# Rescheduling the score-maxima matmuls across the pieces, with some of them interleaved into the query projection on the tensor engine

A Trainium2 kernel in raw Bass, reviewed for correctness before it was run.

## The reference

~~~python
import numpy as np
import jax
import jax.numpy as jnp
def _softmax(x, axis=-1):
    return jax.nn.softmax(x, axis=axis)
def _gelu(x):
    return jax.nn.gelu(x, approximate=True)
def _silu(x):
    return jax.nn.silu(x)
def _sigmoid(x):
    return jax.nn.sigmoid(x)
def _layernorm(x, axis=-1, eps=1e-05):
    m = jnp.mean(x, axis=axis, keepdims=True)
    v = jnp.var(x, axis=axis, keepdims=True)
    return (x - m) / jnp.sqrt(v + eps)
def _scatter_add(tgt, idx, src, axis=0):
    return tgt.at[idx].add(src)
def _segment_sum(src, seg, n):
    return jax.ops.segment_sum(src, seg, n)
kernel_name = 'mk_xattn_seq_d2_seqx_r4_cb2633'
def setup_inputs(seed: int=0):
    np.random.seed(seed)
    _w = jnp.asarray
    def _rec_inputs():
        import jax
        import jax.numpy as jnp
        _rk = jax.random.key(seed)
        x = 7.22e-05 + 1 * jax.random.normal(jax.random.fold_in(_rk, 1), (32, 112, 512), jnp.float32)
        _lenS = 112 - jax.random.randint(jax.random.fold_in(_rk, 7), (32,), 0, max(1, 112 // 4) + 1, jnp.int32)
        _lenS2 = 375 - jax.random.randint(jax.random.fold_in(_rk, 8), (32,), 0, max(1, 375 // 4) + 1, jnp.int32)
        _ctx_2048P = jax.random.normal(jax.random.fold_in(_rk, 11), (32, 16, 512), jnp.float32)
        _ctx_2048c = jax.random.dirichlet(jax.random.fold_in(_rk, 511), 0.3 * jnp.ones((16,), jnp.float32), (32, 375))
        _ctx_2048t = jnp.einsum('bsk,bkd->bsd', _ctx_2048c, _ctx_2048P)
        _ctx_2048t = _ctx_2048t * jax.lax.rsqrt(jnp.mean(jnp.square(_ctx_2048t)) + 1e-12) * 0.953939
        ctx_2048 = 4.13588e-05 + 0.999923 * (_ctx_2048t + 0.3 * jax.random.normal(jax.random.fold_in(_rk, 611), (32, 375, 512), jnp.float32))
        _validS = jnp.arange(112)[None, :] < _lenS[:, None]
        _validS2 = jnp.arange(375)[None, :] < _lenS2[:, None]
        _causal = jnp.tril(jnp.ones((112, 112), dtype=bool))
        mask_Bx1xSxS2_ff0 = jnp.where(jnp.ones((32, 1, 112, 375), dtype=bool), 0.0, -1000000000.0).astype(jnp.float32)
        return (x, ctx_2048, mask_Bx1xSxS2_ff0)
    x, ctx_2048, mask_Bx1xSxS2_ff0 = _rec_inputs()
    def _L0_xattn_setup():
        import jax, jax.numpy as jnp
        import numpy as np
        H = 512
        NH = 32
        KVH = 8
        HD = H // NH
        GROUPS = NH // KVH
        EPS = 1e-06
        B, L, S = (4, 256, 256)
        def _gqa_forward(hidden_state, encoder_hidden_state, encoder_attention_mask, Wq, bq, Wk, bk, Wv, bv, Wo, bo, gamma, beta):
            b, l, _ = hidden_state.shape
            s = encoder_hidden_state.shape[1]
            q = hidden_state @ Wq + bq
            k = encoder_hidden_state @ Wk + bk
            v = encoder_hidden_state @ Wv + bv
            q = q.reshape(b, l, KVH, GROUPS, HD).transpose(0, 2, 3, 1, 4)
            k = k.reshape(b, s, KVH, HD).transpose(0, 2, 1, 3)
            v = v.reshape(b, s, KVH, HD).transpose(0, 2, 1, 3)
            scale = 1.0 / jnp.sqrt(jnp.asarray(HD, q.dtype))
            scores = jnp.einsum('bkgld,bksd->bkgls', q, k) * scale
            scores = scores + encoder_attention_mask[:, :, None, :, :]
            attn = jax.nn.softmax(scores, axis=-1)
            out = jnp.einsum('bkgls,bksd->bkgld', attn, v)
            out = out.transpose(0, 3, 1, 2, 4).reshape(b, l, H)
            out = out @ Wo + bo
            x = out + hidden_state
            mu = jnp.mean(x, axis=-1, keepdims=True)
            var = jnp.var(x, axis=-1, keepdims=True)
            return (x - mu) * jax.lax.rsqrt(var + EPS) * gamma + beta
        key = jax.random.key(seed)
        ks = jax.random.split(key, 12)
        sd = 0.02
        return {'hidden_state': jax.random.normal(ks[0], (B, L, H), jnp.float32), 'encoder_hidden_state': jax.random.normal(ks[1], (B, S, H), jnp.float32), 'encoder_attention_mask': jnp.zeros((B, 1, L, S), jnp.float32), 'Wq': jax.random.normal(ks[2], (H, H), jnp.float32) * sd, 'bq': jnp.zeros((H,), jnp.float32), 'Wk': jax.random.normal(ks[3], (H, KVH * HD), jnp.float32) * sd, 'bk': jnp.zeros((KVH * HD,), jnp.float32), 'Wv': jax.random.normal(ks[4], (H, KVH * HD), jnp.float32) * sd, 'bv': jnp.zeros((KVH * HD,), jnp.float32), 'Wo': jax.random.normal(ks[5], (H, H), jnp.float32) * sd, 'bo': jnp.zeros((H,), jnp.float32), 'gamma': jnp.ones((H,), jnp.float32), 'beta': jnp.zeros((H,), jnp.float32)}
    _L0_xattn_all = _L0_xattn_setup()
    _L0_xattn_in = {k: v for k, v in _L0_xattn_all.items() if k in ('Wq', 'bq', 'Wk', 'bk', 'Wv', 'bv', 'Wo', 'bo', 'gamma', 'beta')}
    del _L0_xattn_all
    def _L1_xattn_setup():
        import jax, jax.numpy as jnp
        import numpy as np
        H = 512
        NH = 32
        KVH = 8
        HD = H // NH
        GROUPS = NH // KVH
        EPS = 1e-06
        B, L, S = (4, 256, 256)
        def _gqa_forward(hidden_state, encoder_hidden_state, encoder_attention_mask, Wq, bq, Wk, bk, Wv, bv, Wo, bo, gamma, beta):
            b, l, _ = hidden_state.shape
            s = encoder_hidden_state.shape[1]
            q = hidden_state @ Wq + bq
            k = encoder_hidden_state @ Wk + bk
            v = encoder_hidden_state @ Wv + bv
            q = q.reshape(b, l, KVH, GROUPS, HD).transpose(0, 2, 3, 1, 4)
            k = k.reshape(b, s, KVH, HD).transpose(0, 2, 1, 3)
            v = v.reshape(b, s, KVH, HD).transpose(0, 2, 1, 3)
            scale = 1.0 / jnp.sqrt(jnp.asarray(HD, q.dtype))
            scores = jnp.einsum('bkgld,bksd->bkgls', q, k) * scale
            scores = scores + encoder_attention_mask[:, :, None, :, :]
            attn = jax.nn.softmax(scores, axis=-1)
            out = jnp.einsum('bkgls,bksd->bkgld', attn, v)
            out = out.transpose(0, 3, 1, 2, 4).reshape(b, l, H)
            out = out @ Wo + bo
            x = out + hidden_state
            mu = jnp.mean(x, axis=-1, keepdims=True)
            var = jnp.var(x, axis=-1, keepdims=True)
            return (x - mu) * jax.lax.rsqrt(var + EPS) * gamma + beta
        key = jax.random.key(seed)
        ks = jax.random.split(key, 12)
        sd = 0.02
        return {'hidden_state': jax.random.normal(ks[0], (B, L, H), jnp.float32), 'encoder_hidden_state': jax.random.normal(ks[1], (B, S, H), jnp.float32), 'encoder_attention_mask': jnp.zeros((B, 1, L, S), jnp.float32), 'Wq': jax.random.normal(ks[2], (H, H), jnp.float32) * sd, 'bq': jnp.zeros((H,), jnp.float32), 'Wk': jax.random.normal(ks[3], (H, KVH * HD), jnp.float32) * sd, 'bk': jnp.zeros((KVH * HD,), jnp.float32), 'Wv': jax.random.normal(ks[4], (H, KVH * HD), jnp.float32) * sd, 'bv': jnp.zeros((KVH * HD,), jnp.float32), 'Wo': jax.random.normal(ks[5], (H, H), jnp.float32) * sd, 'bo': jnp.zeros((H,), jnp.float32), 'gamma': jnp.ones((H,), jnp.float32), 'beta': jnp.zeros((H,), jnp.float32)}
    _L1_xattn_all = _L1_xattn_setup()
    _L1_xattn_in = {k: v for k, v in _L1_xattn_all.items() if k in ('Wq', 'bq', 'Wk', 'bk', 'Wv', 'bv', 'Wo', 'bo', 'gamma', 'beta')}
    del _L1_xattn_all
    return {'x': x, 'ctx_2048': ctx_2048, 'mask_Bx1xSxS2_ff0': mask_Bx1xSxS2_ff0, 'L0_xattn_Wq': _L0_xattn_in['Wq'], 'L0_xattn_bq': _L0_xattn_in['bq'], 'L0_xattn_Wk': _L0_xattn_in['Wk'], 'L0_xattn_bk': _L0_xattn_in['bk'], 'L0_xattn_Wv': _L0_xattn_in['Wv'], 'L0_xattn_bv': _L0_xattn_in['bv'], 'L0_xattn_Wo': _L0_xattn_in['Wo'], 'L0_xattn_bo': _L0_xattn_in['bo'], 'L0_xattn_gamma': _L0_xattn_in['gamma'], 'L0_xattn_beta': _L0_xattn_in['beta'], 'L1_xattn_Wq': _L1_xattn_in['Wq'], 'L1_xattn_bq': _L1_xattn_in['bq'], 'L1_xattn_Wk': _L1_xattn_in['Wk'], 'L1_xattn_bk': _L1_xattn_in['bk'], 'L1_xattn_Wv': _L1_xattn_in['Wv'], 'L1_xattn_bv': _L1_xattn_in['bv'], 'L1_xattn_Wo': _L1_xattn_in['Wo'], 'L1_xattn_bo': _L1_xattn_in['bo'], 'L1_xattn_gamma': _L1_xattn_in['gamma'], 'L1_xattn_beta': _L1_xattn_in['beta']}
def reference(x, ctx_2048, mask_Bx1xSxS2_ff0, L0_xattn_Wq, L0_xattn_bq, L0_xattn_Wk, L0_xattn_bk, L0_xattn_Wv, L0_xattn_bv, L0_xattn_Wo, L0_xattn_bo, L0_xattn_gamma, L0_xattn_beta, L1_xattn_Wq, L1_xattn_bq, L1_xattn_Wk, L1_xattn_bk, L1_xattn_Wv, L1_xattn_bv, L1_xattn_Wo, L1_xattn_bo, L1_xattn_gamma, L1_xattn_beta):
    import jax
    import jax.numpy as jnp
    def _L0_xattn_ref(hidden_state, encoder_hidden_state, encoder_attention_mask, Wq, bq, Wk, bk, Wv, bv, Wo, bo, gamma, beta):
        import jax, jax.numpy as jnp
        import numpy as np
        H = 512
        NH = 32
        KVH = 8
        HD = H // NH
        GROUPS = NH // KVH
        EPS = 1e-06
        B, L, S = (4, 256, 256)
        def _gqa_forward(hidden_state, encoder_hidden_state, encoder_attention_mask, Wq, bq, Wk, bk, Wv, bv, Wo, bo, gamma, beta):
            b, l, _ = hidden_state.shape
            s = encoder_hidden_state.shape[1]
            q = hidden_state @ Wq + bq
            k = encoder_hidden_state @ Wk + bk
            v = encoder_hidden_state @ Wv + bv
            q = q.reshape(b, l, KVH, GROUPS, HD).transpose(0, 2, 3, 1, 4)
            k = k.reshape(b, s, KVH, HD).transpose(0, 2, 1, 3)
            v = v.reshape(b, s, KVH, HD).transpose(0, 2, 1, 3)
            scale = 1.0 / jnp.sqrt(jnp.asarray(HD, q.dtype))
            scores = jnp.einsum('bkgld,bksd->bkgls', q, k) * scale
            scores = scores + encoder_attention_mask[:, :, None, :, :]
            attn = jax.nn.softmax(scores, axis=-1)
            out = jnp.einsum('bkgls,bksd->bkgld', attn, v)
            out = out.transpose(0, 3, 1, 2, 4).reshape(b, l, H)
            out = out @ Wo + bo
            x = out + hidden_state
            mu = jnp.mean(x, axis=-1, keepdims=True)
            var = jnp.var(x, axis=-1, keepdims=True)
            return (x - mu) * jax.lax.rsqrt(var + EPS) * gamma + beta
        return _gqa_forward(hidden_state, encoder_hidden_state, encoder_attention_mask, Wq, bq, Wk, bk, Wv, bv, Wo, bo, gamma, beta)
    def _L1_xattn_ref(hidden_state, encoder_hidden_state, encoder_attention_mask, Wq, bq, Wk, bk, Wv, bv, Wo, bo, gamma, beta):
        import jax, jax.numpy as jnp
        import numpy as np
        H = 512
        NH = 32
        KVH = 8
        HD = H // NH
        GROUPS = NH // KVH
        EPS = 1e-06
        B, L, S = (4, 256, 256)
        def _gqa_forward(hidden_state, encoder_hidden_state, encoder_attention_mask, Wq, bq, Wk, bk, Wv, bv, Wo, bo, gamma, beta):
            b, l, _ = hidden_state.shape
            s = encoder_hidden_state.shape[1]
            q = hidden_state @ Wq + bq
            k = encoder_hidden_state @ Wk + bk
            v = encoder_hidden_state @ Wv + bv
            q = q.reshape(b, l, KVH, GROUPS, HD).transpose(0, 2, 3, 1, 4)
            k = k.reshape(b, s, KVH, HD).transpose(0, 2, 1, 3)
            v = v.reshape(b, s, KVH, HD).transpose(0, 2, 1, 3)
            scale = 1.0 / jnp.sqrt(jnp.asarray(HD, q.dtype))
            scores = jnp.einsum('bkgld,bksd->bkgls', q, k) * scale
            scores = scores + encoder_attention_mask[:, :, None, :, :]
            attn = jax.nn.softmax(scores, axis=-1)
            out = jnp.einsum('bkgls,bksd->bkgld', attn, v)
            out = out.transpose(0, 3, 1, 2, 4).reshape(b, l, H)
            out = out @ Wo + bo
            x = out + hidden_state
            mu = jnp.mean(x, axis=-1, keepdims=True)
            var = jnp.var(x, axis=-1, keepdims=True)
            return (x - mu) * jax.lax.rsqrt(var + EPS) * gamma + beta
        return _gqa_forward(hidden_state, encoder_hidden_state, encoder_attention_mask, Wq, bq, Wk, bk, Wv, bv, Wo, bo, gamma, beta)
    x = _L0_xattn_ref(x, ctx_2048, mask_Bx1xSxS2_ff0, L0_xattn_Wq, L0_xattn_bq, L0_xattn_Wk, L0_xattn_bk, L0_xattn_Wv, L0_xattn_bv, L0_xattn_Wo, L0_xattn_bo, L0_xattn_gamma, L0_xattn_beta)
    x = _L1_xattn_ref(x, ctx_2048, mask_Bx1xSxS2_ff0, L1_xattn_Wq, L1_xattn_bq, L1_xattn_Wk, L1_xattn_bk, L1_xattn_Wv, L1_xattn_bv, L1_xattn_Wo, L1_xattn_bo, L1_xattn_gamma, L1_xattn_beta)
    return x
_drawn_inputs = setup_inputs
def setup_inputs(seed=0):
    import zlib
    import numpy as np
    out = dict(_drawn_inputs(seed))
    spreads = {'L0_xattn_bq': (0.0, 0.8),
     'L0_xattn_bk': (0.0, 0.8),
     'L0_xattn_bv': (0.0, 0.1),
     'L0_xattn_bo': (0.0, 0.1),
     'L0_xattn_gamma': (1.0, 0.2),
     'L0_xattn_beta': (0.0, 0.1),
     'L1_xattn_bq': (0.0, 0.8),
     'L1_xattn_bk': (0.0, 0.8),
     'L1_xattn_bv': (0.0, 0.1),
     'L1_xattn_bo': (0.0, 0.1),
     'L1_xattn_gamma': (1.0, 0.2),
     'L1_xattn_beta': (0.0, 0.1)}
    factors = {'L0_xattn_Wq': 7.785, 'L0_xattn_Wk': 7.647, 'L1_xattn_Wq': 7.666, 'L1_xattn_Wk': 7.548}
    for name, (base, spread) in spreads.items():
        noise = np.random.default_rng([zlib.crc32(name.encode()), seed]).standard_normal(out[name].shape)
        drawn = base * np.exp(spread * noise) if base else spread * noise
        out[name] = jnp.asarray(drawn.astype(out[name].dtype))
    for name, factor in factors.items():
        out[name] = (out[name] * factor).astype(out[name].dtype)
    return out
~~~

## The kernel before

This version passed the check below.

Parts that the change does not touch are left out, as marked.

~~~python
import concourse.bass as bass
from concourse import mybir
from contextlib import ExitStack
F32 = mybir.dt.float32
BF16 = mybir.dt.bfloat16
U32 = mybir.dt.uint32
I32 = mybir.dt.int32
ALU = mybir.AluOpType
ACT = mybir.ActivationFunctionType
AX_X = mybir.AxisListType.X
B, S, S2, D = 32, 112, 375, 512
NH, NKV, HD = 32, 8, 16
NG = NH // NKV
LAYERS = 2
PAR = 2
P = 128
DC = D // P
KC = 3
KCS = S2 // KC
GL = NG * S
SCALE = float(HD) ** -0.5
EPS = 1e-6
LOWEST = -3.0e38
UNITS = LAYERS * B // PAR
PER = B // PAR
TERMS = [(0, 0), (0, 1), (1, 0), (1, 1), (0, 2), (2, 0)]
NT = len(TERMS)
KT = NT * HD
PARTS = 3
KM = KT + PARTS
MLOADS = 4
MROW = B * S * S2 // (MLOADS * KCS)
BLOADS = 4
BROW = B * S * S2 // (BLOADS * P)
assert MROW * MLOADS * KCS == B * S * S2 == BROW * BLOADS * P
PIECES = 12
HALF = PIECES // 2
PAIRS = NH // 2
PAIRS_AT = [2, 2, 1, 2, 0, 1, 1, 1, 2, 2, 1, 1]
PAIR0 = [sum(PAIRS_AT[:k]) for k in range(PIECES + 1)]
HH = NH // 2
NSTACK = 2 * NT
assert KCS * KC == S2 and PAIR0[-1] == PAIRS and KM <= P and PAIR0[7] >= PAIRS // 2
def units(p, i):
    main = i
    ahead = i + p
    post = i - 1 + p
    proj = i + 1
    stored = i - 1
    return main, ahead, post, proj, stored
def exists(p, i):
    return tuple(0 <= n < UNITS for n in units(p, i))
def layers(p, i):
    return tuple(0 if n < PER else 1 for n in units(p, i))
def starts_layer(p, i):
    return isinstance(i, int) and (p, i) == (0, PER - 1)
def first_values(p, i):
    return isinstance(i, int) and (p, i) == (1, -1)
def first_outputs(p, i):
    return isinstance(i, int) and (p, i) == (1, 0)
def need(eng, sem, value):
    if isinstance(value, int) and value <= 0:
        return
    eng.wait_ge(sem, value)
def piece(k):
    half, chunk, pair = k // HALF, (k % HALF) // 2, k % 2
    return chunk, [4 * half + 2 * pair + j for j in range(2)]
def cross_attention_two_layers(nc, xT_d, x_d, ctxT_d, mask_d, mflat_d, W, out):
    y_d = nc.dram_tensor("y_mid", (B, S, D), F32, kind="Internal").ap()
    yT_d = nc.dram_tensor("yT_mid", (B, P, DC * S), F32, kind="Internal").ap()
    mbits_d = mflat_d.rearrange("n p m -> (n p m)").rearrange("(n p m) -> n p m", n=BLOADS, p=P)
    with ExitStack() as ctx:
        def sb(name, shape, dt=F32):
            return ctx.enter_context(nc.sbuf_tensor(name, shape, dt))
        def ps(name, shape, dt=F32):
            return ctx.enter_context(nc.psum_tensor(name, shape, dt))
        def sem(name):
            return ctx.enter_context(nc.semaphore(name))
        def two(make, name, *a):
            return [make(f"{name}{n}", *a) for n in range(2)]
        wq = two(sb, "wq", [P, DC, NG, P])
        wk = two(sb, "wk", [P, DC, P])
        wv = two(sb, "wv", [P, DC, P])
        wo = two(sb, "wo", [P, NG, D])
        bq = two(sb, "bq", [P, NG])
        bqs = two(sb, "bqs", [P, NG])
        bk = two(sb, "bk", [P, 1])
        bv = two(sb, "bv", [KCS, P])
        bo = two(sb, "bo", [S, D])
        gamma = two(sb, "gamma", [S, D])
        beta = two(sb, "beta", [S, D])
        ident = sb("ident", [P, P])
        ident4 = sb("ident4", [S, NG, S])
        negident = sb("negident", [S, S], BF16)
        neghalf = sb("neghalf", [S, 1])
        zero = sb("zero", [S, 1])
        pause = sb("pause", [S, 1])
        warm = sb("warm", [1, 1])
        mcols = sb("mcols", [P, BLOADS])
        mcol = sb("mcol", [P, 1])
        mrow = sb("mrow", [1, 2])
        mflag = sb("mflag", [1, 1], I32)
        ctxT = two(sb, "ctxT", [P, DC, S2])
        xT = two(sb, "xT", [P, DC, S])
        xin = two(sb, "xin", [S, D])
        mask = two(sb, "mask", [S, S2])
        qf = sb("qf", [P, GL])
        qr = sb("qr", [P, GL])
        qp = sb("qp", [P, PARTS, GL], BF16)
        kf = sb("kf", [P, S2])
        kr = sb("kr", [P, S2])
        kp = two(sb, "kp", [P, PARTS, S2], BF16)
        qs = two(sb, "qs", [P, NKV, GL], BF16)
        ks = two(sb, "ks", [P, NKV, S2], BF16)
        vs = two(sb, "vs", [KCS, KC, NKV, HD, 2])
        scratch = sb("scratch", [S, 2, S2])
        mx = two(sb, "mx", [S, NH])
        mr = sb("mr", [S, HH])
        mwide = sb("mwide", [S, P], BF16)
# ... lines 120 to 135 left out
        y = two(sb, "y", [S, D])
        yT = sb("yT", [P, DC, S])
        sc = [ps(f"sc{h}", [P, 512]) for h in range(2)]
        ms = [ps(f"ms{h}", [P, 2, 512]) for h in range(2)]
# ... lines 140 to 158 left out
        v_ps = two(sem, "v_ps")
        q_ps = two(sem, "q_ps")
        o_ps = two(sem, "o_ps")
        t_ps = two(sem, "t_ps")
# ... lines 163 to 176 left out
        m_rows = [two(sem, f"m_rows{p}") for p in range(2)]
        ms_ps = two(sem, "ms_ps")
        m_masked = two(sem, "m_masked")
        max_done = two(sem, "max_done")
# ... lines 181 to 198 left out
        NK, NQ, NV, NW = 2, 2, 2, (4, 10)
        block = ctx.enter_context(nc.Block())
        @block.sync
        def _(sp):
# ... lines 203 to 215 left out
            def load_xT(p, n, layer):
                b, before = batch(p, n, layer), count(n)
                turned = count(16 * (n - PER) + 16) if layer == 1 else 0
                need(sp, q_ps[p], before)
                need(sp, yT_out[p], turned)
                src = xT_d if layer == 0 else yT_d
# ... lines 222 to 235 left out
            def store_yT(p, n):
                b, made = batch(p, n, 0), count(n + 1)
                sp.wait_ge(yT_ready[p], made)
                sp.dma_start(yT_d[b], yT[:, :, :].rearrange("p a b -> p (a b)")).then_inc(yT_out[p], 16)
            def stack_terms(p, h, dst, src, which, of=range(PARTS)):
                for t, parts in enumerate(TERMS):
                    if parts[which] not in of:
                        continue
                    sp.dma_start(dst[HD * t:HD * t + HD, 4 * h:4 * h + 4, :].rearrange("d g n -> d (g n)"),
# ... lines 245 to 249 left out
            def slot(p, i, has, lay):
                main, ahead, post, proj, stored = units(p, i)
                m_ok, a_ok, p_ok, j_ok, s_ok = has
                o = 1 - p
                more = not isinstance(ahead, int) or 0 <= ahead + 1 < UNITS
                if j_ok:
                    keys, queries = count(proj + 1), count(2 * proj + 2)
                if a_ok:
                    load_mask(o, ahead, lay[1])
                    stack_terms(o, 1, ks[o], kp[o], 1)
                if a_ok:
                    stack_terms(o, 1, qs[o], qp, 0)
                if m_ok:
                    max_rows(p, 1, count(2 * main + 2))
                if s_ok:
                    store_y(p, stored, lay[4])
                if more and not (isinstance(ahead, int) and ahead + 1 == 0):
                    after = lay[3] if not isinstance(ahead, int) else 0 if ahead + 1 < PER else 1
                    load_ctx(o, ahead + 1, after)
                    load_xT(o, ahead + 1, after)
                if m_ok:
                    load_x(p, main, lay[0])
                if j_ok:
                    sp.wait_ge(k_p3[p], keys)
                    stack_terms(p, 0, ks[p], kp[p], 1)
                    sp.wait_ge(q_p1[p], queries)
                    stack_terms(p, 0, qs[p], qp, 0, of=(0,))
                if a_ok:
                    max_rows(o, 0, count(2 * ahead + 1))
                if j_ok:
                    sp.wait_ge(q_p2[p], queries)
                    stack_terms(p, 0, qs[p], qp, 0, of=(1,))
                    sp.wait_ge(q_p3[p], queries)
                    stack_terms(p, 0, qs[p], qp, 0, of=(2,))
                if s_ok and lay[4] == 0:
                    store_yT(p, stored)
# ... lines 286 to 323 left out
        def _(pool):
# ... lines 325 to 333 left out
            nc.gpsimd.affine_select(out=ident4[:, :, :], in_=ident4[:, :, :], compare_op=ALU.not_equal, fill=1.0,
                                    base=0, pattern=[[0, NG], [-1, S]], channel_multiplier=1).then_inc(idd, 1)
            nc.gpsimd.affine_select(out=negident[:, :], in_=negident[:, :], compare_op=ALU.not_equal, fill=-1.0,
                                    base=0, pattern=[[-1, S]], channel_multiplier=1).then_inc(idd, 1)
            def slot(p, i, has, lay):
                main, ahead, post, proj, stored = units(p, i)
                m_ok, a_ok, p_ok, j_ok, s_ok = has
                o = 1 - p
                if first_outputs(p, i):
# ... lines 343 to 345 left out
                def max_parts(u, h, n, before):
                    cols = mx[u][:, HH * h:HH * h + HH]
                    done = 4 * (2 * n + h)
                    pool.wait_ge(max_done[u], PAIRS * n + PAIRS // 2 * (h + 1))
                    if before is not None:
                        pool.wait_ge(mt_ps[before[0]], before[1])
                    nc.gpsimd.tensor_tensor(mp[:, 0, :], cols, zero[:, :].to_broadcast([S, HH]), ALU.add).then_inc(m_part[u], 1)
# ... lines 353 to 359 left out
                def weighted(h):
# ... lines 361 to 364 left out
                    nc.gpsimd.tensor_tensor(on[:, cols], oc[:, cols], orec[:, cols], ALU.mult).then_inc(on_ready[o], 1)
                if m_ok:
                    max_parts(p, 1, main, (p, 2 * main + 1))
                if s_ok:
                    pool.wait_ge(ln[p], 3 * (stored + 1))
                    nc.gpsimd.tensor_tensor(rstd[:, :], veps[:, :], neghalf[:, :], ALU.pow).then_inc(rs_ready[p], 1)
                if p_ok:
# ... lines 372 to 374 left out
                    nc.gpsimd.tensor_tensor(res[:, :], xin[o][:, :], bo[lay[2]][:, :], ALU.add).then_inc(res_ready[o], 1)
                if j_ok:
                    pool.wait_ge(k_p1[p], proj + 1)
                    nc.gpsimd.tensor_tensor(kr[:, :], kf[:, :], kp[p][:, 0, :], ALU.subtract).then_inc(k_r[p], 1)
# ... lines 379 to 382 left out
                if a_ok:
                    max_parts(o, 0, ahead, (p, 2 * main + 2) if m_ok else None)
                if j_ok:
                    for h in range(2):
                        cols = slice(GL // 2 * h, GL // 2 * (h + 1))
# ... lines 388 to 390 left out
                if p_ok:
                    weighted(1)
                if j_ok:
                    for h in range(2):
                        cols = slice(GL // 2 * h, GL // 2 * (h + 1))
# ... lines 396 to 400 left out
        def _(act):
            def slot(p, i, has, lay):
                main, ahead, post, proj, stored = units(p, i)
                m_ok, a_ok, p_ok, j_ok, s_ok = has
                o = 1 - p
                if starts_layer(p, i):
                    act.wait_ge(w_in[1], 16 * NW[1])
                    act.wait_ge(consts, 3)
                def exp(k):
                    if not m_ok:
                        return
                    if k == 0 and p_ok:
# ... lines 413 to 419 left out
                def pv_out(u, h, n, before):
                    act.wait_ge(pv_ps[u], 2 * n + h + 1)
                    if before is not None:
                        need(act, sum_in[1 - u], 32 * before)
                        need(act, o_in[1 - u], 32 * before)
# ... lines 425 to 429 left out
                def m_out(u, h, n, before):
                    act.wait_ge(mt_ps[u], 2 * n + h + 1)
                    if before is not None:
                        need(act, m_rows[before[0]][1 - h], 16 * before[1])
                    nc.scalar.copy(mT[:, :], job[0:PARTS * HH, 0:S]).then_inc(mt_evac[u], 1)
                for k in range(PIECES):
# ... lines 436 to 438 left out
                    if k == 1 and p_ok:
                        outputs(o, 1, post)
                    if k == 4 and j_ok:
                        act.wait_ge(k_ps[p], proj + 1)
                        if a_ok:
                            act.wait_ge(k_r[o], ahead + 1)
                        if m_ok:
                            act.wait_ge(stack[p][0], 16 * NSTACK * (main + 1))
                            act.wait_ge(stack[p][1], 16 * NSTACK * (main + 1))
# ... lines 448 to 450 left out
                        nc.scalar.copy(kp[p][:, 0, :], kf[:, :]).then_inc(k_p1[p], 1)
                    if k == 3 and m_ok:
                        m_out(p, 1, main, (p, main + 1))
                    if k == 5 and j_ok:
                        act.wait_ge(k_r[p], proj + 1)
                        nc.scalar.copy(kp[p][:, 1, :], kr[:, :]).then_inc(k_p2[p], 1)
                    if k == 6 and s_ok and lay[4] == 0:
                        act.wait_ge(t_ps[p], stored + 1)
                        if not isinstance(stored, int) or 2 * stored + p > 0:
                            need(act, yT_out[o], 16 * (stored + p))
                        nc.scalar.copy(yT[:, :, :].rearrange("p a b -> p (a b)"), pv[:, 0:GL])\
                          .then_inc(yT_ready[p], 1)
                    if k == 6 and j_ok:
                        act.wait_ge(q_ps[p], proj + 1)
                        if a_ok:
                            act.wait_ge(q_r[o], 2 * (ahead + 1))
                            act.wait_ge(stack[o][0], 16 * NSTACK * (ahead + 1))
                            act.wait_ge(stack[o][1], 16 * NSTACK * (ahead + 1))
                        for c in range(NG):
                            nc.scalar.activation(qf[:, S * c:S * c + S], job[:, S * c:S * c + S], ACT.Identity,
                                                 bias=bqs[lay[3]][:, c:c + 1], scale=SCALE).then_inc(q_evac[p], 1)
                        for h in range(2):
                            cols = slice(GL // 2 * h, GL // 2 * (h + 1))
                            act.wait_ge(q_evac[p], NG * proj + 2 * h + 2)
                            nc.scalar.copy(qp[:, 0, cols], qf[:, cols]).then_inc(q_p1[p], 1)
                    if k == 7 and m_ok:
                        pv_out(p, 0, main, main + p if p_ok else None)
                    if k == 7 and a_ok:
                        m_out(o, 0, ahead, (p, main + 1) if m_ok else None)
                    if k == 9 and m_ok:
                        if p_ok:
                            act.wait_ge(on_ready[o], 2 * post + 2)
                        outputs(p, 0, main)
                    if k == 8 and j_ok:
                        for h in range(2):
                            cols = slice(GL // 2 * h, GL // 2 * (h + 1))
# ... lines 487 to 494 left out
        def _(dve):
            nc.vector.memset(warm[:, :], 0.0).then_inc(warm_set, 1)
            for p in range(PAR):
                nc.vector.memset(qs[p][:, :, :].bitcast(U32), 0)
                nc.vector.memset(ks[p][:, :, :], 1.0)
                last = nc.vector.memset(vs[p][:, :, :, :, 1], 1.0)
            last.then_inc(consts, 1)
            dve.wait_ge(w_q, 16 * NQ)
            nc.vector.tensor_scalar(bqs[0][:, :], bq[0][:, :], SCALE, None, ALU.mult).then_inc(consts, 1)
# ... lines 504 to 512 left out
            def slots(masked):
                def slot(p, i, has, lay):
                    main, ahead, post, proj, stored = units(p, i)
                    m_ok, a_ok, p_ok, j_ok, s_ok = has
                    o = 1 - p
                    if first_values(p, i):
# ... lines 519 to 521 left out
                    if starts_layer(p, i + 1):
                        dve.wait_ge(w_in[1], 16 * NW[1])
                        nc.vector.tensor_scalar(bqs[1][:, :], bq[1][:, :], SCALE, None, ALU.mult).then_inc(consts, 1)
                    def maximum(j):
                        dve.wait_ge(ms_ps[o], PAIRS * ahead + j + 1)
                        if masked:
                            nc.vector.tensor_tensor(scratch[:, :, :], ms[j % 2][0:S, :, 0:S2],
                                                    mask[o][:, :].unsqueeze(1).to_broadcast([S, 2, S2]), ALU.add)\
                              .then_inc(m_masked[o], 1)
                            dve.wait_ge(m_masked[o], PAIRS * ahead + j + 1)
                            nc.vector.tensor_reduce(mx[o][:, 2 * j:2 * j + 2], scratch[:, :, :], AX_X, ALU.max)\
                              .then_inc(max_done[o], 1)
                            dve.wait_ge(max_done[o], PAIRS * ahead + j + 1)
                        else:
                            nc.vector.tensor_reduce(mx[o][:, 2 * j:2 * j + 2], ms[j % 2][0:S, :, 0:S2], AX_X, ALU.max)\
# ... lines 537 to 561 left out
                        nc.vector.bn_aggr(mv[:, :], stats[:, :]).then_inc(ln[p], 1)
                        dve.wait_ge(ln[p], 3 * stored + 2)
                        nc.vector.tensor_scalar(veps[:, :], mv[:, 1:2], EPS, None, ALU.add).then_inc(ln[p], 1)
                    def centred():
                        nc.vector.scalar_tensor_tensor(out=zg[:, :], in0=tsum[:, :], scalar=mv[:, 0:1], in1=gamma[lay[4]][:, :],
                                                       op0=ALU.subtract, op1=ALU.mult).then_inc(zg_ready[p], 1)
                    def result_rows():
                        dve.wait_ge(rs_ready[p], stored + 1)
                        dve.wait_ge(zg_ready[p], stored + 1)
                        need(dve, y_out[p], 16 * stored)
                        if not isinstance(stored, int) or 0 < stored <= PER:
                            need(dve, t_ps[p], stored if lay[4] == 0 else PER)
                        nc.vector.scalar_tensor_tensor(out=y[p][:, :], in0=zg[:, :], scalar=rstd[:, 0:1], in1=beta[lay[4]][:, :],
                                                       op0=ALU.mult, op1=ALU.add).then_inc(y_ready[p], 1)
                    for k in range(PIECES):
                        if k == 0 and a_ok and masked:
                            dve.wait_ge(mask_in[o], 16 * (ahead + 1))
                        if k == 7 and a_ok and not masked:
                            dve.wait_ge(mask_in[o], 16 * (ahead + 1))
                        for step in range(max(PAIRS_AT[k], 1)):
                            if a_ok and step < PAIRS_AT[k]:
                                maximum(PAIR0[k] + step)
                            if k == 0 and step == 0 and s_ok:
                                residual()
                                statistics()
                                deviation()
                            if k == 2 and step == 0 and a_ok:
                                values()
                            if k == 4 and s_ok:
                                centred()
                                result_rows()
                            if k == 4 and p_ok:
                                reciprocal(0)
                            if k == 5 and p_ok:
                                reciprocal(1)
                            if k == 6 and p_ok:
                                reciprocal(2)
                            if k == 7 and p_ok:
                                reciprocal(3)
                return slot
            dve.wait_ge(flag_ok, 2)
            any_mask = dve.value_load(mflag[0:1, 0:1], min_val=0, max_val=1)
            with dve.If(any_mask == 0):
                run(dve, slots(False))
            with dve.Else():
                run(dve, slots(True))
        @block.tensor
        def _(pe):
            def slots(masked):
                def slot(p, i, has, lay):
                    main, ahead, post, proj, stored = units(p, i)
                    m_ok, a_ok, p_ok, j_ok, s_ok = has
                    o = 1 - p
                    if first_values(p, i):
                        pe.wait_ge(w_v, 16 * NV)
                    if first_outputs(p, i):
                        pe.wait_ge(w_in[0], 16 * NW[0])
                    if starts_layer(p, i):
                        pe.wait_ge(w_in[1], 16 * NW[1])
                    job_free = [(o_evac[p], stored + 1) if s_ok else (mt_evac[p], 2 * main + 1) if m_ok else None]
                    def take_job_bank():
                        if job_free[0] is not None:
                            pe.wait_ge(*job_free[0])
                    def scores(k):
                        chunk, groups = piece(k)
                        if k == 0 or k == HALF:
                            pe.wait_ge(m_rows[p][k // HALF], 16 * (main + 1))
                        rows = slice(KCS * chunk, KCS * chunk + KCS)
                        for j, g in enumerate(groups):
                            if k > 0:
                                pe.wait_ge(exp_done[p], 2 * (PIECES * main + k) + j - 1)
                            elif p_ok:
                                pe.wait_ge(exp_done[o], 2 * PIECES * (post + 1) + j - 1)
                            last = nc.tensor.matmul(sc[j][0:KCS, 0:GL], ks[p][0:KM, g, rows], qs[p][0:KM, g, :],
                                                    start=True, stop=not masked)
                            if masked:
                                last = nc.tensor.matmul(sc[j][0:KCS, 0:GL], mask[p][:, rows],
                                                        ident4[:, :, :].rearrange("p c l -> p (c l)"),
                                                        start=False, stop=True)
                            last.then_inc(sc_ps[p], 1)
                    def maximum(j):
                        if j % (PAIRS // 2) == 0:
                            pe.wait_ge(stack[o][2 * j // PAIRS], 16 * NSTACK * (ahead + 1))
                        if j >= 2:
                            pe.wait_ge(max_done[o], PAIRS * ahead + j - 1)
                        elif m_ok:
                            pe.wait_ge(max_done[p], PAIRS * main + PAIRS - 1 + j)
                        for n in range(2):
                            g, c = (2 * j + n) // NG, (2 * j + n) % NG
                            last = nc.tensor.matmul(ms[j % 2][0:S, n, 0:S2], qs[o][0:KT, g, S * c:S * c + S], ks[o][0:KT, g, :],
                                                    start=True, stop=True)
                        last.then_inc(ms_ps[o], 1)
                    def values(u, h, n):
                        if h == 1:
                            pe.wait_ge(pv_evac[u][0], n + 1)
                        else:
                            pe.wait_ge(v_ready[u], n + 1)
                            if s_ok and lay[4] == 0:
                                pe.wait_ge(yT_ready[p], stored + 1)
                            elif j_ok:
                                pe.wait_ge(k_evac[p], proj + 1)
                            elif p_ok:
                                pe.wait_ge(pv_evac[o][1], post + 1)
                        for chunk in range(KC):
                            pe.wait_ge(exp_done[u], 2 * (PIECES * n + HALF * h + 2 * chunk + 2))
                            for j in range(4):
                                last = nc.tensor.matmul(pv[32 * j:32 * j + 32, 0:GL],
                                                        vs[u][:, chunk, 4 * h + j, :, :].rearrange("s d two -> s (d two)"),
                                                        probs[0:KCS, HALF * h + 2 * chunk + j // 2, j % 2, :],
                                                        start=(chunk == 0), stop=(chunk == KC - 1))
                        last.then_inc(pv_ps[u], 1)
                    def max_columns(u, h, n):
                        take_job_bank()
                        pe.wait_ge(m_part[u], 4 * (2 * n + h + 1))
                        nc.tensor.matmul(job[:, 0:S], mwide[:, :], negident[:, :],
                                         start=True, stop=True).then_inc(mt_ps[u], 1)
                        job_free[0] = (mt_evac[u], 2 * n + h + 1)
                    def project_values(chunks):
                        if 0 in chunks:
                            take_job_bank()
                        for c in chunks:
                            for t in range(DC):
                                last = nc.tensor.matmul(job[0:KCS, P * c:P * c + P], ctxT[o][:, t, KCS * c:KCS * c + KCS],
                                                        wv[lay[1]][:, t, :], start=(t == 0), stop=(t == DC - 1))
                        if KC - 1 in chunks:
                            last.then_inc(v_ps[o], 1)
                            job_free[0] = (v_ready[o], ahead + 1)
                    def project_keys(chunks):
                        if 0 in chunks:
                            if p_ok:
                                pe.wait_ge(pv_evac[o][1], post + 1)
                            pe.wait_ge(ctx_in[p], 16 * (proj + 1))
                        for t in chunks:
                            last = nc.tensor.matmul(pv[:, 0:S2], wk[lay[3]][:, t, :], ctxT[p][:, t, :],
                                                    start=(t == 0), stop=(t == DC - 1))
                        if DC - 1 in chunks:
                            last.then_inc(k_ps[p], 1)
                    def project_outputs(heads):
                        if 0 in heads:
                            take_job_bank()
                            pe.wait_ge(on_ready[o], 2 * post + 1)
                        if 2 in heads:
                            pe.wait_ge(on_ready[o], 2 * post + 2)
                        for c in heads:
                            last = nc.tensor.matmul(job[0:S, 0:D], on[:, S * c:S * c + S], wo[lay[2]][:, c, :],
                                                    start=(c == 0), stop=(c == NG - 1))
                        if NG - 1 in heads:
                            last.then_inc(o_ps[o], 1)
                            job_free[0] = (o_evac[o], post + 1)
                    def transpose_rows():
                        if j_ok:
                            pe.wait_ge(k_evac[p], proj + 1)
                        elif p_ok:
                            pe.wait_ge(pv_evac[o][1], post + 1)
                        pe.wait_ge(y_ready[p], stored + 1)
                        for t in range(DC):
                            last = nc.tensor.transpose(pv[:, S * t:S * t + S], y[p][:, P * t:P * t + P], ident[0:S, 0:S])
                        last.then_inc(t_ps[p], 1)
                    def project_queries(heads):
                        if 0 in heads:
                            take_job_bank()
                            pe.wait_ge(xT_in[p], 16 * (proj + 1))
                        for c in heads:
                            for t in range(DC):
                                last = nc.tensor.matmul(job[:, S * c:S * c + S], wq[lay[3]][:, t, c, :], xT[p][:, t, :],
                                                        start=(t == 0), stop=(t == DC - 1))
                        if NG - 1 in heads:
                            last.then_inc(q_ps[p], 1)
                            job_free[0] = (q_evac[p], NG * (proj + 1))
                    for k in range(PIECES):
                        pairs = iter(range(PAIR0[k], PAIR0[k + 1]) if a_ok else ())
                        def next_maximum():
                            for j in [j for _, j in zip(range(1), pairs)]:
                                maximum(j)
                        if m_ok:
                            scores(k)
                        next_maximum()
                        if k == 0 and p_ok:
                            values(o, 1, post)
                        if k == 1 and a_ok:
                            project_values((0, 1))
                        if k == 2 and a_ok:
                            project_values((2,))
                        if k == 3 and j_ok:
                            project_keys((0,))
                        if k == 3 and m_ok:
                            max_columns(p, 1, main)
                        if k == 4 and j_ok:
                            project_keys((1, 2, 3))
                        if k == 5 and j_ok:
                            project_queries((0, 1))
                        if k == 6 and s_ok and lay[4] == 0:
                            transpose_rows()
                        if k == 6 and j_ok:
                            project_queries((2, 3))
                        if k == 7 and m_ok:
                            values(p, 0, main)
                        if k == 7 and a_ok:
                            max_columns(o, 0, ahead)
                        if k >= 8 and p_ok:
                            project_outputs((k - 8,))
                        next_maximum()
                return slot
            pe.wait_ge(idd, 3)
            pe.wait_ge(w_k, 16 * NK)
            pe.wait_ge(w_q, 16 * NQ)
            slots(False)(*FIRST, exists(*FIRST), layers(*FIRST))
            pe.wait_ge(idd, 3)
            pe.wait_ge(flag_col, BLOADS + 1)
            nc.tensor.transpose(sc[0][0:1, 0:P], mcol[:, :], ident[:, :]).then_inc(flag_row, 1)
            pe.wait_ge(flag_ok, 2)
            any_mask = pe.value_load(mflag[0:1, 0:1], min_val=0, max_val=1)
            with pe.If(any_mask == 0):
                run(pe, slots(False), after=FIRST)
            with pe.Else():
                run(pe, slots(True), after=FIRST)
FIRST = (0, -1)
def run(eng, slot, after=None):
    def at(i):
        for p in range(PAR):
            if (p, i) != after:
                slot(p, i, exists(p, i), layers(p, i))
    def loop(first, end, layer):
        with eng.Fori(first, end) as i:
            for p in range(PAR):
                slot(p, i, (True,) * 5, (layer,) * 5)
    for i in range(-1, 2):
        at(i)
    loop(2, PER - 2, 0)
    for i in range(PER - 2, PER + 2):
        at(i)
    loop(PER + 2, UNITS - 2, 1)
    for i in range(UNITS - 2, UNITS + 2):
        at(i)
def kernel(**inputs):
    import numpy as np
    import concourse.bacc as bacc
    from concourse.bass_utils import run_bass_kernel_spmd
    nc = bacc.Bacc("TRN2", target_bir_lowering=False, num_devices=1)
    arrays = {}
    def put(name, a):
        a = np.ascontiguousarray(a)
        arrays["in_" + name] = a
        return nc.dram_tensor("in_" + name, a.shape, mybir.dt.from_np(a.dtype), kind="ExternalInput").ap()
    x = np.asarray(inputs["x"])
    c = np.asarray(inputs["ctx_2048"])
    m = np.asarray(inputs["mask_Bx1xSxS2_ff0"])
    xT_d = put("xT", x.reshape(B, S, DC, P).transpose(0, 3, 2, 1).reshape(B, P, DC * S))
    x_d = put("x", x)
    ctxT_d = put("ctxT", c.reshape(B, S2, DC, P).transpose(0, 3, 2, 1).reshape(B, P, DC * S2))
    mask_d = put("mask", m.reshape(B, S, S2))
    mflat_d = put("mask_bits", m.reshape(MLOADS, KCS, MROW).view(np.uint32))
    W = []
    for L in range(LAYERS):
        w = {k: np.asarray(inputs[f"L{L}_xattn_{k}"])
             for k in ("Wq", "bq", "Wk", "bk", "Wv", "bv", "Wo", "bo", "gamma", "beta")}
        W.append({
            "Wq": put(f"Wq{L}", w["Wq"].reshape(DC, P, 2, 4, NG, HD).transpose(1, 0, 4, 2, 5, 3).reshape(P, DC * D)),
            "Wk": put(f"Wk{L}", w["Wk"].reshape(DC, P, 2, 4, HD).transpose(1, 0, 2, 4, 3).reshape(P, DC * P)),
            "Wv": put(f"Wv{L}", w["Wv"].reshape(DC, P, P).transpose(1, 0, 2).reshape(P, DC * P)),
            "Wo": put(f"Wo{L}", w["Wo"].reshape(NKV, NG, HD, D).transpose(0, 2, 1, 3).reshape(P, NG * D)),
            "bq": put(f"bq{L}", w["bq"].reshape(2, 4, NG, HD).transpose(0, 3, 1, 2).reshape(P, NG)),
            "bk": put(f"bk{L}", w["bk"].reshape(2, 4, HD).transpose(0, 2, 1).reshape(P, 1)),
            "bv": put(f"bv{L}", w["bv"].reshape(1, P)),
            "bo": put(f"bo{L}", w["bo"].reshape(1, D)),
            "gamma": put(f"gamma{L}", w["gamma"].reshape(1, D)),
            "beta": put(f"beta{L}", w["beta"].reshape(1, D)),
        })
    out = nc.dram_tensor("out", (B, S, D), F32, kind="ExternalOutput").ap()
    cross_attention_two_layers(nc, xT_d, x_d, ctxT_d, mask_d, mflat_d, W, out)
    r = run_bass_kernel_spmd(nc, [arrays], core_ids=[0])
    return r.results[0]["out"]
~~~

## The change

The change spreads the matmuls that feed the row maxima more evenly over a slot. `PAIRS_AT` moves pairs from pieces 1 and 3 to pieces 5 and 6. In those pieces the tensor engine places each half of a pair between the matmuls of `project_queries`, so that it has projection work to issue while the vector engine drains the `ms` banks. `maximum(j, of)` takes the halves to issue, waits on its first half and signals on its second, and `q_ps` is attached to the last projection matmul.

~~~diff
--- before.py
+++ after.py
@@ -35,9 +35,9 @@
 assert MROW * MLOADS * KCS == B * S * S2 == BROW * BLOADS * P
 PIECES = 12
 HALF = PIECES // 2
 PAIRS = NH // 2
-PAIRS_AT = [2, 2, 1, 2, 0, 1, 1, 1, 2, 2, 1, 1]
+PAIRS_AT = [2, 1, 1, 1, 0, 2, 2, 1, 2, 2, 1, 1]
 PAIR0 = [sum(PAIRS_AT[:k]) for k in range(PIECES + 1)]
 HH = NH // 2
 NSTACK = 2 * NT
 assert KCS * KC == S2 and PAIR0[-1] == PAIRS and KM <= P and PAIR0[7] >= PAIRS // 2
@@ -638,20 +638,21 @@
                                 last = nc.tensor.matmul(sc[j][0:KCS, 0:GL], mask[p][:, rows],
                                                         ident4[:, :, :].rearrange("p c l -> p (c l)"),
                                                         start=False, stop=True)
                             last.then_inc(sc_ps[p], 1)
-                    def maximum(j):
-                        if j % (PAIRS // 2) == 0:
+                    def maximum(j, of=(0, 1)):
+                        if 0 in of and j % (PAIRS // 2) == 0:
                             pe.wait_ge(stack[o][2 * j // PAIRS], 16 * NSTACK * (ahead + 1))
-                        if j >= 2:
+                        if 0 in of and j >= 2:
                             pe.wait_ge(max_done[o], PAIRS * ahead + j - 1)
-                        elif m_ok:
+                        elif 0 in of and m_ok:
                             pe.wait_ge(max_done[p], PAIRS * main + PAIRS - 1 + j)
-                        for n in range(2):
+                        for n in of:
                             g, c = (2 * j + n) // NG, (2 * j + n) % NG
                             last = nc.tensor.matmul(ms[j % 2][0:S, n, 0:S2], qs[o][0:KT, g, S * c:S * c + S], ks[o][0:KT, g, :],
                                                     start=True, stop=True)
-                        last.then_inc(ms_ps[o], 1)
+                        if 1 in of:
+                            last.then_inc(ms_ps[o], 1)
                     def values(u, h, n):
                         if h == 1:
                             pe.wait_ge(pv_evac[u][0], n + 1)
                         else:
@@ -716,27 +717,32 @@
                         pe.wait_ge(y_ready[p], stored + 1)
                         for t in range(DC):
                             last = nc.tensor.transpose(pv[:, S * t:S * t + S], y[p][:, P * t:P * t + P], ident[0:S, 0:S])
                         last.then_inc(t_ps[p], 1)
-                    def project_queries(heads):
+                    def project_queries(heads, maxima):
                         if 0 in heads:
                             take_job_bank()
                             pe.wait_ge(xT_in[p], 16 * (proj + 1))
                         for c in heads:
                             for t in range(DC):
                                 last = nc.tensor.matmul(job[:, S * c:S * c + S], wq[lay[3]][:, t, c, :], xT[p][:, t, :],
                                                         start=(t == 0), stop=(t == DC - 1))
+                                n = DC * (c - heads[0]) + t
+                                if n == 2 * DC - 1 and NG - 1 in heads:
+                                    last.then_inc(q_ps[p], 1)
+                                if n % 2 == 0 and n // 4 < len(maxima):
+                                    maximum(maxima[n // 4], (n % 4 // 2,))
                         if NG - 1 in heads:
-                            last.then_inc(q_ps[p], 1)
                             job_free[0] = (q_evac[p], NG * (proj + 1))
                     for k in range(PIECES):
                         pairs = iter(range(PAIR0[k], PAIR0[k + 1]) if a_ok else ())
                         def next_maximum():
                             for j in [j for _, j in zip(range(1), pairs)]:
                                 maximum(j)
                         if m_ok:
                             scores(k)
-                        next_maximum()
+                        if k not in (5, 6) or not j_ok:
+                            next_maximum()
                         if k == 0 and p_ok:
                             values(o, 1, post)
                         if k == 1 and a_ok:
                             project_values((0, 1))
@@ -748,13 +754,13 @@
                             max_columns(p, 1, main)
                         if k == 4 and j_ok:
                             project_keys((1, 2, 3))
                         if k == 5 and j_ok:
-                            project_queries((0, 1))
+                            project_queries((0, 1), list(pairs))
                         if k == 6 and s_ok and lay[4] == 0:
                             transpose_rows()
                         if k == 6 and j_ok:
-                            project_queries((2, 3))
+                            project_queries((2, 3), list(pairs))
                         if k == 7 and m_ok:
                             values(p, 0, main)
                         if k == 7 and a_ok:
                             max_columns(o, 0, ahead)
~~~

## The check

The check is the build for the chip, then a run in the instruction-level simulator with its race detector on. The run must end, and the outputs must be finite and agree with the reference within bounds. The ways it can end:

A. it passes
B. a data race: two accesses to the same memory (SBUF, PSUM or DRAM) that nothing orders, a PSUM bank conflict among them
C. a semaphore race: a wait that different increments can meet, or an increment or clear that is not ordered with a wait and can change what the wait sees
D. deadlock or hang: instructions wait on each other for ever, whether the build finds the cycle, the simulator stops, or the run times out
E. NaN or inf turns up in an output or on the way
F. wrong values: finite, but they differ from the reference by more than the check allows
G. a read of memory that was never written or still holds another tile's data, or an access out of bounds
H. the build refuses the kernel: no space, an operand or instruction that the hardware rules do not allow, or a check of the builder such as low-precision accumulation
I. the chip stops the program with an error

## The review, before the run

**Pair counts.** The new `PAIRS_AT` sums to 16, and `PAIR0` is 0,2,3,4,5,5,7,9,10,12,14,15,16. `PAIR0[7]` is 9, so the assert holds.

**Tensor engine emission.** With `j_ok`, piece 5 issues pairs 5 and 6 and piece 6 issues pairs 7 and 8. `n` runs 0..7, and the halves come at n = 0, 2, 4, 6. `list(pairs)` drains the iterator, so the closing `next_maximum()` adds nothing. In slot (0, 31), `a_ok` holds without `j_ok`, and the two ordinary calls issue both pairs. In slot (0, -1) the iterator is empty. Safe.

**`ms` banks and `ms_ps`.** The first half waits on `max_done[o]`, and the second follows on the same engine. `ms_ps` rises once per pair, on the second half. Safe.

**Accumulation in `job`.** The interleaved groups write other PSUM tensors. The Trainium skill's PSUM page limits what a group's first matmul clears to its own bank, so the open `job` group keeps its sums. `q_ps` fires at n = 7 with heads (2, 3), on the true last matmul. Safe.

**Deadlock.** Pair 8 waits for pair 6's reduction and `stack[o][1]`. Pair 7 waits for pair 5's reduction, which follows `result_rows()` and `reciprocal(0)` on the vector engine. None of these visible waits needs `q_ps` of the same slot. `max_columns(o, 0, ahead)` needs pairs 0..7, all issued by piece 6. No cycle found.

**Vector engine: the place that deserves the least trust.** `PAIRS_AT` also drives this engine's loop, which the change leaves alone:

`for step in range(max(PAIRS_AT[k], 1)):`

The tasks at pieces 0 and 2 carry `step == 0`. These do not:

`if k == 5 and p_ok: reciprocal(1)`
`if k == 6 and p_ok: reciprocal(2)`

Pieces 5 and 6 formerly had one pair each, and piece 4 has none, so the missing guard was harmless. Both counts are now 2. The vector engine emits reciprocals 0, 1, 1, 2, 2, 3 in every slot with `p_ok`, from (1, 0) on.

The body of `reciprocal` is not shown. Its result is consumed by Pool in `weighted(h)`: `tensor_tensor(on[:, cols], oc[:, cols], orec[:, cols], ALU.mult)`. Pool must learn of completion through a semaphore. The likely form is one increment per quarter, with waits at 4·post + 2 and 4·post + 4.

- First unit: `weighted(0)` is released by the first `reciprocal(1)`. The second `reciprocal(1)` then rewrites a quarter of `orec` that Pool may be reading. Between the two, in the branch without a mask, the vector engine waits only for `ms_ps`, which does not depend on `weighted(0)`. The tensor engine does not wait on `on_ready` until piece 8.
- Also in the first unit: the count reaches 4 after the first `reciprocal(2)`, so `weighted(1)` may read the last quarter before `reciprocal(3)`.
- Next unit of that parity: if the index is per unit and the semaphore rises six times per unit, the count is already 6 when `weighted(0)` asks for 6. Pool no longer waits for fresh reciprocals. If the semaphore is shared by both parities, the drift is the same in kind.

If only odd quarters signal, the count is 3 per unit instead of 2, with the same result. A data race on `orec` follows in either case. The increments come from one in-order engine, so a complaint about the semaphore itself is less likely. Stale `orec` would give wrong finite values, and an early read in the first unit could meet unwritten bytes, but the race detector should report first.

**Shapes, dtypes, numerics.** Operands and slices of the moved matmuls are unchanged.

Chances: A 2%, B 79%, C 5%, D 2%, E 2%, F 5%, G 4%, H 1%, I 0%.
Forecast: B.

## The result

The version failed with a data race.

~~~text
RaceCondition: Single-core race (core 0)
WRITE(orec) without proper synchronization with prior op WRITE(orec) which is DVE instruction #58, but this WRITE is only synchronized with DVE instructions through #55.
Prior Instruction I-4514 : DVE Reciprocal out=[dt.float32@orec_set+112:[[448, 128], [1, 112]]] in=[dt.float32@osum_set+112:[[448, 128], [1, 112]]]  update:S[o_rec0]++1
Current Instruction I-4517 : DVE Reciprocal out=[dt.float32@orec_set+112:[[448, 128], [1, 112]]] in=[dt.float32@osum_set+112:[[448, 128], [1, 112]]]  update:S[o_rec0]++1
~~~

## The repair

A later version passed the same check. Against the failing version:

~~~diff
--- before.py
+++ after.py
@@ -584,25 +584,25 @@
                             if k == 0 and step == 0 and s_ok:
                                 residual()
                                 statistics()
                                 deviation()
                             if k == 2 and step == 0 and a_ok:
                                 values()
                             if k == 4 and s_ok:
                                 centred()
                                 result_rows()
-                            if k == 4 and p_ok:
+                            if k == 4 and step == 0 and p_ok:
                                 reciprocal(0)
-                            if k == 5 and p_ok:
+                            if k == 5 and step == 0 and p_ok:
                                 reciprocal(1)
-                            if k == 6 and p_ok:
+                            if k == 6 and step == 0 and p_ok:
                                 reciprocal(2)
-                            if k == 7 and p_ok:
+                            if k == 7 and step == 0 and p_ok:
                                 reciprocal(3)
                 return slot
             dve.wait_ge(flag_ok, 2)
             any_mask = dve.value_load(mflag[0:1, 0:1], min_val=0, max_val=1)
             with dve.If(any_mask == 0):
                 run(dve, slots(False))
             with dve.Else():
                 run(dve, slots(True))
         @block.tensor
~~~

## Why

**The fault.** `PAIRS_AT` sets how many pairs the tensor engine and the vector engine each handle in a piece. The change raised pieces 5 and 6 from one pair to two and rearranged only the tensor engine's code. The vector engine still ran

`for step in range(max(PAIRS_AT[k], 1)):`

with `if k == 5 and p_ok: reciprocal(1)` and `if k == 6 and p_ok: reciprocal(2)` inside it. Neither line tests `step`, so each was emitted twice in a slot. The old counts for pieces 4 to 7 were 0, 1, 1, 1, which gave one step each.

**How the message comes about.** Both instructions in the message write `orec_set+112` with the same access pattern and raise `o_rec0`. Offset 112 equals `S`, so this is the second quarter, which fits `reciprocal(1)`. `o_rec0` fits parity `o` = 0, hence `p` = 1. The first slot with `p_ok` is (1, 0), where `post` = 0 and `stored` = -1, so `s_ok` is false.

There, in the branch without a mask, the vector engine runs this order from piece 3 on:
- reduction of pair 4
- `reciprocal(0)`
- reduction of pair 5
- `reciprocal(1)`
- reduction of pair 6
- `reciprocal(1)` again

Before the second `reciprocal(1)`, the visible wait is the one on `ms_ps` for pair 6. The tensor engine issued pair 6 after `pe.wait_ge(max_done[o], PAIRS * ahead + j - 1)`. With j = 6 that asks for five reductions of the unit, pairs 0 to 4. So through that wait the vector engine knows no more than that its own reductions up to pair 4 are complete.

If that reduction is #55, then `reciprocal(0)` is #56, pair 5 is #57 and the first `reciprocal(1)` is #58. This is exactly the gap in the message: prior write #58, synchronised through #55. The two instruction numbers between I-4514 and I-4517 also fit one wait and one reduction.

**The second consequence.** The message shows `update:S[o_rec0]++1` on both writes. If the other quarters signal in the same way, a unit raises the semaphore six times instead of four. Pool's waits on it are left out, so how far they are met early is not shown.

**The repair.** `step == 0` on the lines for k == 5 and k == 6 restores one write and one increment per quarter. That removes the cause, since the repeated instruction is no longer emitted. A wait placed between the two writes could have quieted this message, but would have left the six increments (not run).

The same guard on k == 4 and k == 7 changes nothing under this `PAIRS_AT`: `max(0, 1)` and `max(1, 1)` both give one step. It only protects against a later redistribution. The split `maximum(j, of)`, the moved `q_ps` increment and the interleaving in `project_queries` are untouched by the repair, and the repaired version passed with them, so they play no part.

**Not settled.** The body of `reciprocal` and the full vector instruction count are not shown, so slot (1, 0) is a fit and not a proof. No run shows whether Pool's read of `orec` would have been reported next.

## On a chip

The reported pair alone would probably do no harm: both instructions have the same input and output, so either order of the two writes leaves the same values. The drain between vector ops is not what makes it harmless: the Trainium skill's VectorE page says that the drain is not a data-visibility fence. The extra `o_rec0` increments could do real harm by letting Pool read `orec` before a quarter is fresh, giving wrong values; that rests on the increments in the message and on Pool's waits, which are not shown.

## The review in hindsight

The forecast was right. The deciding step was to follow `PAIRS_AT` into the vector engine's loop, which the diff does not touch, and to see that the tasks at pieces 5 and 6 lack the `step == 0` test that those at pieces 0 and 2 carry. The guess of one increment per quarter is confirmed for the second quarter by `update:S[o_rec0]++1`.

One flaw: the review set the rewrite against Pool's read of `orec`. The tool stopped at an earlier pair, the two vector writes themselves. The review noted that, in the branch without a mask, only `ms_ps` is waited for between them, but did not ask whether program order on one engine satisfies the race detector. The masked path's `dve.wait_ge(max_done[o], PAIRS * ahead + j + 1)`, a wait of the vector engine on its own reduction, was a visible hint that it does not. Working `j - 1` through for pair 6 would have shown in advance that, in the branch without a mask, no visible wait covers the first of the two writes.

## What to carry to other kernels

When a change edits a table that drives a loop, find every loop that reads the table, on every engine, and list what each body emits at the new counts. A task that should run once per outer step needs an explicit guard or a place outside the inner loop; a count that happened to be one hides its absence. Two vector-engine writes of the same bytes with no wait covering the first were reported as a race here, even though they were the same instruction repeated. A repeated instruction also repeats its semaphore increment, so recount the waits as well.
